# A change to a kernel

A Trainium2 kernel in raw Bass. Each change is traced through the code before it is run; then its result is given, and at the end why.

## The inputs

The reference program's inputs, by name, type and shape:

~~~text
x: float32 [4, 512, 256]
ctx_2048: float32 [4, 1601, 512]
mask_BxS2_if0: int32 [4, 1601]
L0_xattn_W_in: float32 [256, 256]
L0_xattn_b_in: float32 [256]
L0_xattn_g_res: float32 [256]
L0_xattn_g_init: float32 [512]
L0_ffn_gate_w: float32 [256, 8]
L0_ffn_w1: float32 [8, 256, 1024]
L0_ffn_w3: float32 [8, 256, 1024]
L0_ffn_w2: float32 [8, 1024, 256]
~~~

## The kernel

This version passes the check below. Parts that the changes do not touch are left out, as marked.

~~~python
import math
from contextlib import ExitStack
import numpy as np
import concourse.bass as bass
from concourse import mybir
P = 128
B, S, D = 4, 512, 256
S2, CD = 1601, 512
E, F = 8, 1024
T = B * S
TPB = S // P
PAIRS = TPB // 2
KD, KF = D // P, F // P
HALF = F // 2
# ... lines 15 to 17 left out
STEP_PAIRS = BLOCKS // 2
TABLE = 2 + 2 * STEP_PAIRS + 3
Q = 32
NQ = P // Q
PREV_BIT = 3
F_OWN, F_CHUNK, F_BOTH, F_LOAD1, F_LOAD3, F_LOAD2, F_RUN = (1 << n for n in range(6, 13))
CHUNK_BIT, LONE_BIT = 13, 14
# ... lines 25 to 30 stand in the diff
KH = KF // 2
def build(nc, x, ctx, lens, w_in, b_in, g_res, g_init, gate_w, w1, w3, w2, out):
    f32, f32r, bf16, f16 = mybir.dt.float32, mybir.dt.float32r, mybir.dt.bfloat16, mybir.dt.float16
# ... lines 34 to 38 left out
    a, c = float(np.exp(-dt)), float(np.exp(logp))
    decay = [c * a ** k for k in range(P) if c * a ** k >= float(np.finfo(np.float32).tiny)]
    stack = ExitStack()
    with stack:
        def sb(name, shape, dtype, on=stack):
            return on.enter_context(nc.sbuf_tensor(name, shape, dtype))
        def sem(name):
            return stack.enter_context(nc.semaphore(name))
# ... lines 47 to 53 left out
        tri_b, ones_b, ident_b = (sb(n, [P, P], bf16) for n in ("tri_b", "ones_b", "ident_b"))
        decayT = sb("decayT", [P, 2 * P], f32)
        iota_f = sb("iota_f", [P, P], f32)
        iota_b = sb("iota_b", [P, P], bf16)
        ids_f = sb("ids_f", [P, T // P + 1], f32)
        neg_half = sb("neg_half", [P, 2 * TPB], f32)
        win = sb("win", [P, KD, D], f32)
        gres = sb("gres", [P, KD], f32)
        gate = sb("gate", [P, KD, E], f32)
        ginit = sb("ginit", [P, D], f32)
        bin_ = sb("bin", [P, D], f32)
        zeros = sb("zeros", [P, D], f32)
        UP = 2 * KD * F
        RAW = UP + KF * D
        raw = sb("raw", [P, 2, RAW], f32)
        raw_up = raw[:, :, 0:UP].rearrange("p s (m k f) -> p s m k f", m=2, k=KD)
        raw_dn = raw[:, :, UP:RAW].rearrange("p s (k d) -> p s k d", k=KF)
        raw_chunk = raw[:, :, :].rearrange("p s (m c) -> p (s m) c", m=3)
# ... lines 72 to 77 stand in the diff
        gact = sb("gact", [P, F], f32)
        hmul = sb("hmul", [P, F], f32)
        dep, hp = (t[:, :].rearrange("p (j d) -> p j d", d=D) for t in (gact, hmul))
        with ExitStack() as early:
            sb("first_slot", [P, 2, RAW], f32, early)
# ... lines 83 to 100 stand in the diff
        vin = sb("vin", [P, 2 * TPB], f32)
        rs = sb("rs", [P, 2, 2 * TPB], f32)
        nb1 = sb("nb1", [P, TPB], f32)
# ... lines 104 to 118 left out
        base = sb("base", [P, E], f32)
# ... lines 120 to 131 left out
        idx_all = sb("idx_all", [P, TABLE], i32)
        widx_all = sb("widx_all", [P, TABLE], i32)
        NBC = B * CH
        with ExitStack() as early:
            ln_i = sb("ln_i", [P, B, CH], i32, early)
            ln_f = sb("ln_f", [P, 4, B, CH], f32, early)
            keep = sb("keep", [P, 4 * NBC], f32, early)
            ln_s = sb("ln_s", [P, 4, B, CH], f32, early)
            ln_c = sb("ln_c", [P, 4, NBC], i32, early)
            ln_t = sb("ln_t", [P, NBC], i32, early)
            ln_b = sb("ln_b", [P, 4, NBC], i32, early)
            ln_v = sb("ln_v", [P, 8, NBC], f32, early)
            ln_p = sb("ln_p", [P, 3, NBC], i32, early)
        with ExitStack() as early:
# ... lines 146 to 153 stand in the diff
        nblk = sb("nblk", [P, E], f32)
        cum = sb("cum", [P, E], f32)
        start = sb("start", [P, E], f32)
        stepm = sb("stepm", [P, 4, E], f32)
        steps = sb("steps", [P, 4], f32)
        low = sb("low", [P, 4], f32)
# ... lines 160 to 162 left out
        table = sb("table", [1, TABLE], i32)
# ... lines 164 to 168 left out
        xblk = sb("xblk", [P, 2, D], f32)
        xT_hi = sb("xT_hi", [P, 2, KD, P], f32r)
        xT_lo = sb("xT_lo", [P, 2, KD, P], f32r)
        yblk = sb("yblk", [P, 2, D], f32)
        iota_i = yblk[:, 0, 0:P].bitcast(i32)
        ids_i = yblk[:, 1, 0:T // P + 1].bitcast(i32)
        bank = [stack.enter_context(nc.psum_tensor(f"bank{n}", [P, HALF], f32)) for n in range(8)]
        pT, pH, pD = bank[0:2], bank[2:4], bank[4:6]
        p_logit = bank[7][:, 192:192 + TPB * E]
# ... lines 178 to 184 stand in the diff
        p_word = bank[4][0:1, 0:TABLE]
        p_win = bank[2]
        p_gate, p_lin = [bank[0], bank[2]], [bank[1], bank[3]]
        p_hT = bank[4:6]
# ... lines 189 to 197 stand in the diff
            lohot_ready hi_step wturn_mm wturn_ready w_rows list_mm idx_step fields_ready word_ready word_mm
            blocks_ready bf16_ready idx_ready z_rows tbl_step table_ready
            raw_first raw_ready hi_ready lo_first lo_ready x1_rows added_rows
# ... lines 201 to 209 left out
        blk_in = [sem(f"blk_in{q}") for q in range(2)]
        wtok_in = [sem(f"wtok_in{q}") for q in range(2)]
# ... lines 212 to 217 stand in the diff
            if m < 2:
                cols = slice((n & 1) * HALF, (n & 1) * HALF + HALF)
# ... lines 220 to 239 left out
        def settle(eng):
            eng.sem_inc(s[f"settled_{'pool' if eng is nc.gpsimd else 'sp'}"], 1)
# ... lines 242 to 261 left out
        def split_hi(act, raw3, m):
            act.activation(split_chunk[:, ds(raw3 * 2 + m, 1)], raw_chunk[:, ds(raw3 + m, 1)], ACT.Copy)\
# ... lines 264 to 270 left out
        def _(sp):
            sp.wait_ge(s["keep_ready"], 1)
            sp.dma_start(ln_i[0:FULL, :, :], lens[:, 0:FULL * CH].rearrange("b (p c) -> p b c", c=CH))\
              .then_inc(s["lens_in"], 16)
# ... lines 275 to 281 stand in the diff
                  .then_inc(x_in[b], 16)
            load_x(0)
            load_ctx(0)
            sp.dma_start(ginit[:, :], g_init[0:D].unsqueeze(0).broadcast_to([P, D])).then_inc(s["small_in"], 16)
            sp.dma_start(bin_[:, :], b_in.unsqueeze(0).broadcast_to([P, D])).then_inc(s["small_in"], 16)
            sp.dma_start(win[:, :, :], w_in.rearrange("(k p) n -> p k n", p=P)).then_inc(s["small_in"], 16)
# ... lines 288 to 308 stand in the diff
                sp.wait_ge(s["z_ready"], TPB * (b + 1))
                sp.dma_start(z_dram[b * S:(b + 1) * S, :].rearrange("(j p) d -> p j d", p=P), z[:, b % 2])\
# ... lines 311 to 319 stand in the diff
            x1_out(0)
            dep_out(3)
# ... lines 322 to 330 left out
            sp.wait_ge(s["wturn_ready"], 1)
            sp.dma_start(w_dram.rearrange("(n p) o -> n (p o)", p=P), w_turned[:, :]).then_inc(s["w_rows"], 16)
            sp.wait_ge(s["table_ready"], 1)
            def exchange(i, q, half):
                for part in range(2):
                    sp.wait_ge(s["swap_ready"], 2 * i + part + 1)
                    if after(i, 2):
                        settle(sp)
                        sp.wait_ge(swapped[q][part], 16 * half)
# ... lines 340 to 342 left out
                for part in range(2):
                    sp.wait_ge(parked[q][part], 16 * (half + 1))
                    if after(i, 2):
                        settle(sp)
                        sp.wait_ge(s[f"hT{part}lo_ready"], i - 1)
# ... lines 348 to 354 left out
            for q in range(2):
                for part in range(2):
                    sp.wait_ge(swapped[q][part], ((less_two + 3 - q) >> 1) * 16)
                    settle(sp)
        @block.gpsimd
        def _(pool):
# ... lines 361 to 363 left out
            pool.iota(iota_i, pattern=[[1, P]], base=0, channel_multiplier=0).then_inc(s["affine_step"], 1)
            pool.iota(ids_i, pattern=[[P, T // P + 1]], base=1, channel_multiplier=1)\
# ... lines 366 to 368 left out
            pool.affine_select(out=ident[:, :], in_=ident[:, :], compare_op=ALU.not_equal, fill=1.0,
                               base=0, pattern=[[-1, P]], channel_multiplier=1).then_inc(s["consts"], 1)
            pool.affine_select(out=tri[:, :], in_=tri[:, :], compare_op=ALU.is_gt, fill=0.0,
                               base=0, pattern=[[1, P]], channel_multiplier=-1).then_inc(s["consts"], 1)
            for k, v in enumerate(decay):
                if k:
                    pool.wait_ge(s["affine_step"], 6 + k)
# ... lines 376 to 381 stand in the diff
                    pool.dma_start(out[T + a:T + a + n, :], zeros[0:n, :]).then_inc(s["added_rows"], 16)
            def pow1(b):
                pool.wait_ge(s["vin_ready"], 2 * (b + 1))
                pool.tensor_tensor(rs[:, b % 2], vin[:, :], neg_half[:, :], ALU.pow).then_inc(s["rs_ready"], 1)
            def gather(b):
                pool.wait_ge(s["plug_ready"], 1)
                pool.wait_ge(dep_rows[b], 16)
                if b >= 2:
                    pool.wait_ge(s["xd_ready"], b - 1)
                for j in range(TPB):
                    n = b * TPB + j
                    pool.indirect_dma_start(dg[:, b % 2, j, :], None, depool_dram[b][:, :],
# ... lines 394 to 407 left out
            gather(2)
            pow2(1)
# ... lines 410 to 415 stand in the diff
                settle(pool)
                pool.indirect_dma_start(xblk[:, q, :], None, z_dram[:, :],
# ... lines 418 to 425 left out
            def add_rows(i, q):
# ... lines 427 to 430 left out
                pool.indirect_dma_start(out[:, :], bass.IndirectOffsetOnAxis(ap=itok[:, q:q + 1], axis=0),
                                        yblk[:, q, :], None, compute_op=ALU.add).then_inc(s["added_rows"], 16)
# ... lines 433 to 435 left out
            pool.wait_ge(s["sq_ready"], B * TPB)
# ... lines 437 to 480 left out
                settle(pool)
        @block.scalar
# ... lines 483 to 493 stand in the diff
                for j in range(TPB):
                    if b >= 1:
                        act.wait_ge(s["tn_ready"], TPB * b)
                    act.activation(hn[:, j, :], x_all[:, b * TPB + j, :], ACT.Identity,
                                   scale=rs[:, b % 2, TPB + j:TPB + j + 1], bias=nb1[:, j:j + 1])\
                       .then_inc(s["hn_ready"], 1)
            def transposed_first(b):
                if b >= 2:
                    act.wait_ge(s["hmm_ready"], TPB * (b - 1))
                for n in range(PAIRS):
                    act.wait_ge(s["tn_ready"], b * TPB + 2 * n + 2)
                    act.activation(pair(hnT[b % 2], n), pT[n][:, :], ACT.Copy)\
                       .then_inc(s["hnT_ready"], 1)
# ... lines 507 to 514 left out
            def transposed_second(b):
                if b >= 1:
                    act.wait_ge(s["logit_mm"], b)
                for n in range(PAIRS):
                    act.wait_ge(s["tz_ready"], b * TPB + 2 * n + 2)
                    act.activation(pair(zT, n), pT[n][:, :], ACT.Copy)\
# ... lines 521 to 523 left out
                act.activation(egap[:, :], gap[:, :], ACT.Exp).then_inc(s["egap_ready"], 1)
            def first_hi(m):
# ... lines 526 to 538 stand in the diff
            norm_second(0)
            transposed_second(0)
# ... lines 541 to 554 left out
            act.activation(w_turned[:, :], p_wT, ACT.Copy).then_inc(s["wturn_ready"], 1)
# ... lines 556 to 559 left out
            def xT(i, q):
                act.wait_ge(s["xT_done"], i + 1)
                act.activation(xT_hi[:, q], p_xT, ACT.Copy).then_inc(s["xThi_ready"], 1)
# ... lines 563 to 576 left out
            def y(i, q, count):
                act.wait_ge(s["y_done"], i + 2)
                act.wait_ge(s["added_rows"], OUT_INIT + 16 * (i - 1))
                act.wait_ge(wtok_in[q], 16 * count)
                act.activation(yblk[:, q, :], p_y, ACT.Copy, scale=wtok[:, q:q + 1]).then_inc(s["y_ready"], 1)
# ... lines 582 to 614 left out
        def _(dve):
# ... lines 616 to 618 left out
            dve.memset(keep[:, :].rearrange("p (n c) -> p n c", c=CH)[:, :, 0:1], 0.0).then_inc(s["keep_ready"], 1)
            dve.memset(zeros[:, :], 0.0).then_inc(s["pad_ready"], 1)
            dve.memset(base[:, :], 0.0).then_inc(s["base_step"], 1)
            dve.memset(ones[:, :], 1.0).then_inc(s["bf16_ready"], 1)
            dve.memset(ones_b[:, :], 1.0).then_inc(s["bf16_ready"], 1)
            dve.wait_ge(s["affine_step"], 5)
            dve.tensor_copy(iota_f[:, :], iota_i).then_inc(s["iota_ready"], 1)
# ... lines 626 to 632 stand in the diff
            dve.wait_ge(s["consts"], 2)
            dve.tensor_copy(tri_b[:, :], tri[:, :]).then_inc(s["bf16_ready"], 1)
# ... lines 635 to 640 stand in the diff
                dve.wait_ge(s["keep_ready"], 3)
                dve.tensor_copy(ln_f[:, :, :, :], ln_i[:, :, :].bitcast(u8).rearrange("p b (c k) -> p k b c", k=4))\
                   .then_inc(s["bytes_ready"], 1)
                dve.wait_ge(s["bytes_ready"], 1)
                dve.tensor_tensor_scan(ln_s[:, :, :, :].rearrange("p k b c -> p (k b c)"), keep[:, :],
                                       ln_f[:, :, :, :].rearrange("p k b c -> p (k b c)"), 0.0, ALU.mult, ALU.add)\
                   .then_inc(s["scan_ready"], 1)
                dve.wait_ge(s["prefix_ready"], 1)
                dve.tensor_tensor(ln_c[:, :, :].rearrange("p k (b c) -> p (k b) c", c=CH),
                                  ln_s[:, :, :, :].rearrange("p k b c -> p (k b) c"),
                                  p_prefix.unsqueeze(2).broadcast_to([P, 4 * B, CH]), ALU.add)\
                   .then_inc(s["carry_step"], 1)
                n = 1
                for k in range(4):
                    dve.wait_ge(s["carry_step"], n)
                    dve.tensor_scalar(ln_b[:, k, :], ln_c[:, k, :], 255, None, ALU.bitwise_and)\
                       .then_inc(s["carry_step"], 1)
                    n += 1
                    if k < 3:
                        dve.tensor_scalar(ln_t[:, :], ln_c[:, k, :], 8, None, ALU.logical_shift_right)\
                           .then_inc(s["carry_step"], 1)
                        dve.wait_ge(s["carry_step"], n + 1)
                        dve.tensor_tensor(ln_c[:, k + 1, :], ln_c[:, k + 1, :], ln_t[:, :], ALU.add)\
                           .then_inc(s["carry_step"], 1)
                        n += 2
                idx, lo_i, hi_i = (ln_p[:, n_, :] for n_ in range(3))
                dve.wait_ge(s["carry_step"], n)
                dve.scalar_tensor_tensor(low, ln_b[:, 1, :], 256.0, ln_b[:, 0, :], ALU.mult, ALU.add)\
                   .then_inc(s["carry_step"], 1)
                dve.scalar_tensor_tensor(high, ln_b[:, 3, :], 256.0, ln_b[:, 2, :], ALU.mult, ALU.add)\
                   .then_inc(s["carry_step"], 1)
                dve.wait_ge(s["carry_step"], n + 2)
                dve.tensor_scalar(lowok, low, float(S), None, ALU.is_le).then_inc(s["carry_step"], 1)
                dve.tensor_scalar(lowneg, low, float(65536 + 1 - S), None, ALU.is_ge).then_inc(s["carry_step"], 1)
                dve.tensor_scalar(idx, low, float(S - 1), None, ALU.add).then_inc(s["carry_step"], 1)
                dve.wait_ge(s["carry_step"], n + 5)
# ... lines 677 to 706 stand in the diff
                dve.tensor_scalar(plugf[:, :, :].rearrange("p b j -> p (b j)"), p_plug, -1.0, 0.0, ALU.add, ALU.max)\
                   .then_inc(s["bmask_ready"], 1)
                dve.wait_ge(s["bmask_ready"], 2)
                dve.tensor_scalar(plugi[:, :], plugf[:, :, :].rearrange("p b j -> p (b j)"), float(S2 - 1), None,
                                  ALU.min).then_inc(s["plug_ready"], 1)
            def stats_first(b):
                dve.wait_ge(x_in[b], 16)
                for j in range(TPB):
                    dve.bn_stats(st1[:, j, :], x_all[:, b * TPB + j, :]).then_inc(s["st1_ready"], 1)
# ... lines 716 to 718 left out
                dve.wait_ge(s["sq_ready"], TPB * (b + 1))
                if b >= 1:
                    dve.wait_ge(s["rs_ready"], b)
                dve.tensor_scalar(vin[:, 0:TPB], sumsq[:, b % 2, :], 1.0 / CD, EPS_RMS, ALU.mult, ALU.add)\
                   .then_inc(s["vin_ready"], 1)
                dve.wait_ge(s["mv1_ready"], TPB * (b + 1))
                dve.tensor_scalar(vin[:, TPB:2 * TPB], mv1[:, :, 1], 1.0 + EPS_RMS, EPS_LN * EPS_RMS,
                                  ALU.mult, ALU.add).then_inc(s["vin_ready"], 1)
            def norm_first(b):
                dve.wait_ge(s["rs_ready"], b + 1)
                if b >= 1:
                    dve.wait_ge(s["hn_ready"], TPB * b)
                dve.scalar_tensor_tensor(nb1[:, :], mv1[:, :, 0], -1.0, rs[:, b % 2, TPB:2 * TPB],
                                         ALU.mult, ALU.mult).then_inc(s["nb1_ready"], 1)
                dve.wait_ge(ctx_in[b], 16)
                if b == 0:
                    dve.wait_ge(s["small_in"], 16 * 5)
# ... lines 736 to 742 stand in the diff
                    dve.wait_ge(dep_rows[b - 1], 16)
                for n in range(PAIRS):
                    dve.wait_ge(s["depmm_ready"], b * TPB + 2 * n + 2)
# ... lines 746 to 764 stand in the diff
                    dve.bn_aggr(mv2[:, j, :], st2[:, j, :]).then_inc(s["mv2_ready"], 1)
                dve.wait_ge(s["mv2_ready"], TPB * (b + 1))
                if b >= 1:
                    dve.wait_ge(s["z_ready"], TPB * b)
                dve.tensor_scalar(vin2[:, :], mv2[:, :, 1], EPS_LN, None, ALU.add).then_inc(s["vin2_ready"], 1)
            def norm_second(b):
                dve.wait_ge(s["rs2_ready"], b + 1)
                dve.scalar_tensor_tensor(nb2[:, :], mv2[:, :, 0], -1.0, rs2[:, :], ALU.mult, ALU.mult)\
                   .then_inc(s["nb2_ready"], 1)
            rows_made = [0]
            def next_rows(count):
# ... lines 776 to 804 left out
            def choices(b):
                dve.wait_ge(s["topf_ready"], b + 1)
                dve.tensor_tensor(oh[:, :, tiles_of(b), :], iota_f[:, 0:E].unsqueeze(1).unsqueeze(1)
                                  .broadcast_to([P, 2, TPB, E]),
                                  topf[:, :, :].unsqueeze(3).broadcast_to([P, 2, TPB, E]),
                                  ALU.is_equal).then_inc(s["oh_ready"], 1)
# ... lines 811 to 901 left out
            def scale_win():
                dve.wait_ge(s["small_in"], 16 * 5)
                dve.wait_ge(s["wT_ready"], 1)
                for k in range(KD):
                    dve.tensor_scalar(win[:, k, :], p_win[:, k * D:(k + 1) * D], gres[:, k:k + 1], None, ALU.mult)\
# ... lines 907 to 938 stand in the diff
            next_rows(6)
            norm_second(3)
# ... lines 941 to 945 left out
            count = [0]
            def tbl(ins, rows=0):
                count[0] += 1
                ins.then_inc(s["tbl_step"], 1)
                next_rows(rows)
                dve.wait_ge(s["tbl_step"], count[0])
            dve.wait_ge(s["base_step"], 1 + B)
            dve.wait_ge(s["bf16_ready"], 4 + FIELDS)
            tbl(dve.tensor_scalar(n_i[:, :], base[:, :], float(P - 1), None, ALU.add), 1)
            tbl(dve.tensor_scalar(n_i[:, :], n_i[:, :], 7, None, ALU.logical_shift_right), 1)
# ... lines 956 to 962 stand in the diff
            tbl(dve.tensor_reduce(blk_v, startm, AX.X, ALU.add), 1)
            tbl(dve.tensor_tensor(blk_v, blk_v, rank_hi[:, :, :].rearrange("p r j -> p (r j)"), ALU.add))
            next_rows(2)
            halves = [slice(r * B * TPB, (r + 1) * B * TPB) for r in range(2)]
            full3 = [P, B * TPB, TABLE]
            for r, half in enumerate(halves):
                dve.tensor_tensor(hi_eq[:, half, :], iota_f[:, 0:TABLE].unsqueeze(1).broadcast_to(full3),
                                  blk[:, r, :].unsqueeze(2).broadcast_to(full3), ALU.is_equal)\
# ... lines 971 to 978 left out
            dve.scalar_tensor_tensor(unused[:, :], number[:, :], 0.0, ids_f[:, B * TPB:B * TPB + 1]
                                     .broadcast_to([P, TABLE]), ALU.is_equal, ALU.mult).then_inc(s["idx_step"], 1)
# ... lines 981 to 985 left out
            dve.tensor_scalar(blocks_i[:, :], cum[0:1, E - 1:E], -2.0, None, ALU.add).then_inc(s["blocks_ready"], 1)
# ... lines 987 to 989 left out
            dve.tensor_scalar(last_, cum[:, :], at, None, ALU.is_equal).then_inc(s["fields_ready"], 1)
# ... lines 991 to 995 left out
            dve.tensor_reduce(steps[:, :], stepm[:, :, :], AX.X, ALU.add).then_inc(s["fields_ready"], 1)
# ... lines 997 to 1002 left out
            dve.tensor_scalar(f_e, e_, float(E - 1), None, ALU.min).then_inc(s["fields_ready"], 1)
            dve.tensor_scalar(f_before, e_before, float(E - 1), None, ALU.min).then_inc(s["fields_ready"], 1)
            dve.tensor_scalar(low2, e_, float(E - 2), None, ALU.is_le).then_inc(s["fields_ready"], 1)
            dve.tensor_scalar(low3, e_, float(E - 3), None, ALU.is_le).then_inc(s["fields_ready"], 1)
            dve.tensor_scalar(f_run, cum[:, E - 1:E], at, None, ALU.is_ge).then_inc(s["fields_ready"], 1)
            dve.tensor_scalar(f_lone, e_, e_before, 2.0, ALU.subtract, ALU.is_ge).then_inc(s["fields_ready"], 1)
            dve.wait_ge(s["fields_ready"], 12)
            dve.tensor_scalar(f_own, j_, 0.0, None, ALU.is_equal).then_inc(s["fields_ready"], 1)
# ... lines 1011 to 1127 left out
                meta(i, q)
            less_two = blocks_less_two(dve)
            over_steps(dve, step)
# ... lines 1131 to 1158 stand in the diff
                    mm = pe.transpose(pT[j // 2][:, (j % 2) * D + k * P:(j % 2) * D + (k + 1) * P],
                                      src[:, j, k * P:(k + 1) * P], ident[:, :])
                mm.then_inc(signal, 1)
            def depool(b):
                if b == 0:
                    pe.wait_ge(s["affine_step"], 6 + len(decay))
                if b >= 1:
                    pe.wait_ge(s["dep_ready"], PAIRS * b)
                for j in range(TPB):
                    pe.wait_ge(s["hp_ready"], b * TPB + j + 1)
                    acc = pD[j // 2][:, (j % 2) * D:(j % 2 + 1) * D]
                    mm = pe.matmul(acc, decayT[:, 0:P], hp[:, j, :], start=True, stop=(j == 0))
                    if j:
                        mm = pe.matmul(acc, decayT[:, P:2 * P], hp[:, j - 1, :], start=False, stop=True)
                    mm.then_inc(s["depmm_ready"], 1)
            def turned(b):
                if 1 <= b <= 2:
                    pe.wait_ge(s["hnT_ready"], PAIRS * b)
                elif b > 2:
                    pe.wait_ge(s["zT_ready"], PAIRS * (b - 2))
                for j in range(TPB):
                    pe.wait_ge(s["hn_ready"], b * TPB + j + 1)
                    transposes(hn, j, s["tn_ready"])
            def through_win(b):
# ... lines 1183 to 1189 stand in the diff
                        mm = pe.matmul(pH[j // 2][:, (j % 2) * D:(j % 2 + 1) * D],
                                       hnT[b % 2][:, j, k * P:(k + 1) * P], win[:, k, :],
                                       start=(k == 0), stop=(k == KD - 1))
                    mm.then_inc(s["hmm_ready"], 1)
            def router(b):
                pe.wait_ge(s["hnT_ready"], PAIRS * min(b + 3, B))
                if b >= 1:
                    pe.wait_ge(s["zT_ready"], PAIRS * b)
# ... lines 1198 to 1200 left out
            def logits_of(b):
                if b >= 1:
                    pe.wait_ge(s["logit_ready"], b)
                for j in range(TPB):
                    pe.wait_ge(s["zT_ready"], b * PAIRS + j // 2 + 1)
                    for k in range(KD):
                        mm = pe.matmul(p_logit[:, j * E:(j + 1) * E], zT[:, j, k * P:(k + 1) * P], gate[:, k, :],
                                       start=(k == 0), stop=(k == KD - 1))
                mm.then_inc(s["logit_mm"], 1)
            def ranks(b):
# ... lines 1211 to 1214 left out
                for j in range(TPB - 1):
                    more = TPB - 1 - j
                    pe.matmul(p_rank.rearrange("p (j e) -> p j e", e=E)[:, j + 1:TPB, :], ones_b[:, :],
                              picked[:, j:j + 1, :].broadcast_to([P, more, E]), start=False, stop=(j == TPB - 2))
                for j in range(TPB):
                    mm = pe.matmul(p_total, ones_b[:, :], picked[:, j, :], start=(j == 0), stop=(j == TPB - 1))
                mm.then_inc(s["rank_mm"], 1)
# ... lines 1222 to 1225 left out
            def lists():
                for r in range(2):
                    pe.wait_ge(s["hi_step"], r + 1)
                    for n in range(r * B * TPB, (r + 1) * B * TPB):
# ... lines 1230 to 1255 stand in the diff
            through_win(1)
            router(0)
            turned(3)
            logits_of(0)
            through_win(2)
# ... lines 1261 to 1263 left out
            through_win(3)
# ... lines 1265 to 1267 left out
            pe.wait_ge(s["pad_ready"], 1)
# ... lines 1269 to 1275 left out
            pe.wait_ge(s["lohot_ready"], N_LIST)
# ... lines 1277 to 1280 left out
            pe.matmul(p_word, word[:, :], ident[:, 0:TABLE], start=True, stop=True).then_inc(s["word_mm"], 1)
            keep_clock(3)
            def three(acc, x_hi, x_lo, w_hi, w_lo, start, stop):
                for n, (xp, wp) in enumerate(((x_hi, w_hi), (x_hi, w_lo), (x_lo, w_hi))):
                    for out_, w_ in zip(acc, wp):
                        mm = pe.matmul(out_, xp, w_, start=start and n == 0, stop=stop and n == 2)
                return mm
            def xT(i, q, half):
                pe.wait_ge(blk_in[q], 16 * (half + 1))
                for k in range(KD):
                    mm = pe.transpose(p_xT[:, k * P:(k + 1) * P], xblk[:, q, k * P:(k + 1) * P], ident[:, :])
                mm.then_inc(s["xT_done"], 1)
            def up(slot, q, part):
# ... lines 1294 to 1296 left out
                for k in range(KD):
                    mm = three((p_gate[part][:, :], p_lin[part][:, :]), xT_hi[:, q, k, :], xT_lo[:, q, k, :],
                               weights(up_hi, k), weights(up_lo, k), k == 0, k == KD - 1)
                mm.then_inc(s[f"up{part}_done"], 1)
            def hT_last(part):
                pe.wait_ge(s["drainperm_ready"], part + 1)
                for k in range(KF // 2):
                    f0 = (part * KF // 2 + k) * P
                    mm = pe.transpose(p_hT[part][:, k * P:(k + 1) * P], gact[:, f0:f0 + P], ident[:, :])
                mm.then_inc(s[f"th{part}_done"], 1)
            def down(i, q, e, slot, ready, counts):
# ... lines 1308 to 1310 left out
                for k in range(KF):
# ... lines 1312 to 1314 left out
                    mm = three((p_y,), hT_hi[:, q, k, :], hT_lo[:, q, k, :], w_hi, w_lo, k == 0, k == KF - 1)
# ... lines 1316 to 1349 left out
def kernel(**inputs):
# ... lines 1351 to 1356 left out
    for name in _INS:
        a = _np.ascontiguousarray(inputs[name])
        arrays[f"in_{name}"] = a
        args.append(nc.dram_tensor(f"in_{name}", a.shape, _mybir.dt.from_np(a.dtype), kind="ExternalInput").ap())
    args.append(nc.dram_tensor("out_0", (T + P, D), _mybir.dt.float32, kind="ExternalOutput").ap())
# ... lines 1362 to 1364 left out
~~~

## The check

Each version is built for the chip and then run in the instruction-level simulator with its race detector on. The run must end, and the outputs must be finite and agree with the reference within bounds. A version can fail by a data race, a semaphore race, a deadlock, NaN or inf, wrong values, a read of memory that it has not written, or a refusal by the build. The simulator fills memory that was never written with NaN and refuses most reads of bytes that still belong to an earlier tile.

## Change 1, to the kernel above

~~~diff
--- before.py
+++ after.py
@@ -25,6 +25,8 @@
 FIELDS = 11
 OUT_INIT = 48
 CH = -(-S2 // P)
+LO = 32
+HI, NA = S // LO, P // LO
 FULL = S2 // CH
 PIECES = 4
 RAW_SEM = 16 * 3 * PIECES
@@ -72,6 +74,8 @@
         with ExitStack() as early:
             batch = sb("batch", [P, 4, TPB, D], f32, early)
             hn, hnT, zT = batch[:, 0], [batch[:, 1], batch[:, 2]], batch[:, 3]
+            upto = zT[0:LO, 0:NA // 2, :].rearrange("p j d -> p (j d)").rearrange("p (a t) -> p a t", a=NA)
+            upto_b = zT[0:LO, NA // 2, :].bitcast(bf16).rearrange("p (a t) -> p a t", a=NA)
             N_LIST = 2 * B * TPB
         hT = sb("hT", [P, 2, 2, KF, P], f32r)
         hT_hi, hT_lo = hT[:, 0], hT[:, 1]
@@ -83,18 +87,19 @@
             x_all = sb("x_all", [P, B * TPB, D], f32, early)
             ctx_sb = sb("ctx_sb", [P, 2, TPB, CD], f32, early)
             z = sb("z", [P, 2, TPB, D], f32, early)
-            onehot_lo = sb("onehot_lo", [P, 2, CH, P], bf16, early)
+            onehots = sb("onehots", [P, B * CH * (LO + HI)], bf16, early)
             lo_hot = ctx_sb[:, :, :, :].rearrange("p q j d -> p (q j d)")[:, 0:N_LIST * P // 2].bitcast(f16)\
                 .rearrange("p (n c) -> p n c", c=P)
-            early_rows = onehot_lo[:, :, :, :].rearrange("p q k t -> p (q k t)")
-            hi_eq = early_rows[:, 0:N_LIST * TABLE].bitcast(f16).rearrange("p (n c) -> p n c", c=TABLE)
-            startm = early_rows[:, N_LIST * TABLE:N_LIST * (TABLE + 2 * E)].bitcast(f32)\
+            pos_lo = onehots[:, 0:B * CH * LO].rearrange("p (n c) -> p n c", c=LO)
+            pos_hi = onehots[:, B * CH * LO:B * CH * (LO + HI)].rearrange("p (n c) -> p n c", c=HI)
+            hi_eq = onehots[:, 0:N_LIST * TABLE].bitcast(f16).rearrange("p (n c) -> p n c", c=TABLE)
+            startm = onehots[:, N_LIST * TABLE:N_LIST * (TABLE + 2 * E)].bitcast(f32)\
                 .rearrange("p (n e) -> p n e", e=E)
         split = sb("split", [P, 2, 2, RAW], f32r)
         up_hi, up_lo = (split[:, :, n, 0:UP].rearrange("p s (m k f) -> p s m k f", m=2, k=KD) for n in range(2))
         split_chunk = split[:, :, :, :].rearrange("p s n (m c) -> p (s n m) c", m=3)
         dn_hi, dn_lo = (split[:, :, n, UP:RAW].rearrange("p s (k d) -> p s k d", k=KF) for n in range(2))
-        iota_m8 = sb("iota_m8", [P, TPB], f32)
+        iota_less = sb("iota_less", [P, HI], f32)
         sumsq = sb("sumsq", [P, 2, TPB], f32)
         st1 = sb("st1", [P, TPB, 6], f32)
         mv1 = sb("mv1", [P, TPB, 2], f32)
@@ -146,8 +151,7 @@
             dg = sb("dg", [P, 2, TPB, D], f32, early)
         swap_in = sb("swap_in", [P, 2, 2, NQ, KH, Q], f32)
         swap_out = sb("swap_out", [P, 2, 2, NQ, KH, Q], f32)
-        onehot_hi = sb("onehot_hi", [P, NBC, TPB], bf16)
-        bmask = sb("bmask", [P, B, TPB], bf16)
+        bmask = sb("bmask", [LO, B, TPB, NA], bf16)
         plugf = sb("plugf", [P, B, TPB], f32)
         plugi = sb("plugi", [P, B * TPB], i32)
         n_i = sb("n_i", [P, E], i32)
@@ -178,7 +182,7 @@
         p_rank = bank[6][:, 64:64 + TPB * E]
         p_total = bank[6][:, 128:128 + E]
         p_prefix = bank[7][:, 0:4 * B]
-        p_count = bank[7][:, 64:64 + B * TPB]
+        p_count = bank[7][0:LO, 64:64 + B * HI]
         p_plug = bank[7][:, 128:128 + B * TPB]
         p_idx = bank[7][:, 256:256 + TABLE]
         p_wT = bank[5][0:2 * B * TPB, 0:P]
@@ -189,9 +193,9 @@
         p_xT = bank[6][:, 0:D]
         p_y = bank[7][:, 0:D]
         names = """lens_in small_in consts keep_ready bytes_ready iota_ready wT_ready scan_ready prefix_ready
-            carry_step onehot_ready count_ready bmask_ready plugmm_ready plug_ready gw_ready pad_ready
+            carry_step onehot_ready count_ready bmask_ready upto_ready plugmm_ready plug_ready gw_ready pad_ready
             ids_ready base_step affine_step sq_ready st1_ready mv1_ready vin_ready rs_ready nb1_ready
-            hn_ready tn_ready hnT_ready hp_ready depmm_ready dep_ready hmm_ready xd_ready x1_ready
+            hn_ready tn_ready hnT_ready hp_ready depmm_ready dep_ready hmm_ready xd_ready xh_ready
             st2_ready mv2_ready vin2_ready rs2_ready nb2_ready z_ready tz_ready zT_ready logit_mm
             logit_ready top_ready topi_ready topf_ready gap_ready egap_ready den_ready
             wts_ready oh_ready picked_ready rank_mm posf_ready posm_ready rank_ready
@@ -212,6 +216,10 @@
         parked = [[sem(f"parked{q}_{part}") for part in range(2)] for q in range(2)]
         swapped = [[sem(f"swapped{q}_{part}") for part in range(2)] for q in range(2)]
         block = stack.enter_context(nc.Block(no_gpsimd_drain=True))
+        def ctx_of(b):
+            if b < 2:
+                return ctx_sb[:, b]
+            return raw[:, 1, (b - 2) * TPB * CD:(b - 1) * TPB * CD].rearrange("p (j d) -> p j d", d=CD)
         def pair(t, n):
             return t[:, 2 * n:2 * n + 2, :].rearrange("p j d -> p (j d)")
         def raw_piece(eng, e, slot, signal, m, n):
@@ -275,7 +283,7 @@
             sp.dma_start(ln_i[FULL:FULL + 1, :, 0:S2 - FULL * CH],
                          lens[:, FULL * CH:S2].unsqueeze(0)).then_inc(s["lens_in"], 16)
             def load_ctx(b):
-                sp.dma_start(ctx_sb[:, b % 2], ctx[b, 0:S, :].rearrange("(j p) d -> p j d", p=P))\
+                sp.dma_start(ctx_of(b), ctx[b, 0:S, :].rearrange("(j p) d -> p j d", p=P))\
                   .then_inc(ctx_in[b], 16)
             def load_x(b):
                 sp.dma_start(x_all[:, b * TPB:(b + 1) * TPB, :], x[b].rearrange("(j p) d -> p j d", p=P))\
@@ -288,21 +296,16 @@
             with nc.allow_non_contiguous_dma(reason="256 elements"):
                 sp.dma_start(gres[:, :], g_res.rearrange("(k p) -> p k", p=P)).then_inc(s["small_in"], 16)
             sp.dma_start(gate[:, :, :], gate_w.rearrange("(k p) n -> p k n", p=P)).then_inc(s["small_in"], 16)
-            load_x(1)
-            load_ctx(1)
-            load_x(2)
-            load_x(3)
+            for b in range(1, B):
+                load_ctx(b)
+                load_x(b)
             sp.wait_ge(s["pad_ready"], 1)
             sp.dma_start(z_dram[T:T + P, :], zeros[:, :]).then_inc(s["z_rows"], 16)
-            def next_ctx(b):
-                sp.wait_ge(s["hp_ready"], TPB * (b - 1))
-                sp.wait_ge(s["sq_ready"], TPB * (b - 1))
-                load_ctx(b)
             def dep_out(b):
                 sp.wait_ge(s["dep_ready"], PAIRS * (b + 1))
                 sp.dma_start(depool_dram[b].rearrange("(j p) d -> p j d", p=P), dep).then_inc(dep_rows[b], 16)
             def x1_out(b):
-                sp.wait_ge(s["x1_ready"], PAIRS * (b + 1))
+                sp.wait_ge(s["xd_ready"], b + 1)
                 sp.dma_start(out[b * S:(b + 1) * S, :].rearrange("(j p) d -> p j d", p=P),
                              x_all[:, b * TPB:(b + 1) * TPB, :]).then_inc(s["x1_rows"], 16)
             def z_rows_out(b):
@@ -311,9 +314,7 @@
                   .then_inc(z_out[b], 16)
             def first_weights(m):
                 raw_load(sp, 0, 0, s["raw_first"], (m,))
-            next_ctx(2)
             dep_out(0)
-            next_ctx(3)
             dep_out(1)
             dep_out(2)
             first_weights(0)
@@ -376,6 +377,11 @@
                 pool.affine_select(out=decayT[:, :], in_=decayT[:, :], compare_op=ALU.not_equal, fill=v,
                                    base=-k, pattern=[[1, 2 * P]], channel_multiplier=-1)\
                     .then_inc(s["affine_step"], 1)
+            pool.memset(upto, 1.0).then_inc(s["upto_ready"], 1)
+            pool.wait_ge(s["upto_ready"], 1)
+            pool.affine_select(out=upto, in_=upto, compare_op=ALU.is_ge, fill=0.0,
+                               base=0, pattern=[[-LO, NA], [1, P]], channel_multiplier=-1)\
+                .then_inc(s["upto_ready"], 1)
             def pad_out():
                 pool.wait_ge(s["pad_ready"], 1)
                 for a, n in ((0, P // 2), (P // 2, P // 4), (P * 3 // 4, P // 4)):
@@ -410,6 +416,8 @@
             gather(3)
             pow2(2)
             pow2(3)
+            pool.wait_ge(s["sq_ready"], B * TPB)
+            pool.wait_ge(s["hp_ready"], B * TPB)
             raw_load(pool, 1, 1, s["raw_ready"])
             def block_rows(i, q):
                 pool.wait_ge(s["gidx_ready"], i + 1)
@@ -483,11 +491,13 @@
         def _(act):
             def squares(b):
                 act.wait_ge(ctx_in[b], 16)
+                if b >= 2:
+                    act.wait_ge(s["vin_ready"], 2 * (b - 1))
                 for j in range(TPB):
                     n = b * TPB + j
                     if n >= 2:
                         act.wait_ge(s["sq_ready"], n - 1)
-                    act.activation(xblk[:, n % 2, :].bitcast(bf16), ctx_sb[:, b % 2, j, :], ACT.Square,
+                    act.activation(xblk[:, n % 2, :].bitcast(bf16), ctx_of(b)[:, j, :], ACT.Square,
                                    accum_out=sumsq[:, b % 2, j:j + 1]).then_inc(s["sq_ready"], 1)
             def norm_first(b):
                 act.wait_ge(s["nb1_ready"], b + 1)
@@ -526,13 +536,15 @@
                 act.wait_ge(s["raw_first"], RAW_SEM)
                 split_hi(act, 0, m)
             squares(0)
+            act.wait_ge(s["upto_ready"], 2)
+            act.activation(upto_b, upto, ACT.Copy).then_inc(s["upto_ready"], 1)
+            squares(1)
             norm_first(0)
-            squares(1)
+            squares(2)
             transposed_first(0)
-            squares(2)
             norm_first(1)
+            squares(3)
             transposed_first(1)
-            squares(3)
             norm_first(2)
             transposed_first(2)
             norm_first(3)
@@ -626,7 +638,7 @@
             dve.tensor_copy(ids_f[:, :], ids_i).then_inc(s["ids_ready"], 1)
             dve.wait_ge(s["iota_ready"], 1)
             dve.tensor_copy(iota_b[:, :], iota_f[:, :]).then_inc(s["iota_ready"], 1)
-            dve.tensor_scalar(iota_m8[:, :], iota_f[:, 0:TPB], -8.0, None, ALU.add).then_inc(s["iota_ready"], 1)
+            dve.tensor_scalar(iota_less[:, :], iota_f[:, 0:HI], -float(HI), None, ALU.add).then_inc(s["iota_ready"], 1)
             for n, value in enumerate((1, 1 << PREV_BIT, F_OWN, F_CHUNK, F_BOTH, F_LOAD1, F_LOAD3, F_LOAD2, F_RUN,
                                        1 << CHUNK_BIT, 1 << LONE_BIT)):
                 dve.memset(weights[:, n:n + 1], float(value)).then_inc(s["bf16_ready"], 1)
@@ -635,6 +647,7 @@
             dve.tensor_copy(ident_b[:, :], ident[:, :]).then_inc(s["bf16_ready"], 1)
             dve.wait_ge(s["ids_ready"], 1)
             dve.tensor_scalar(minus_ids[:, :], ids_f[:, :], -1.0, None, ALU.mult).then_inc(s["ids_ready"], 1)
+            lengths_done = []
             low, high, lowok, lowneg, ok0, ok1, ok, hif = (ln_v[:, n_, :] for n_ in range(8))
             def lengths():
                 dve.wait_ge(s["lens_in"], 32)
@@ -677,30 +690,28 @@
                 dve.scalar_tensor_tensor(ok0, high, 0.0, lowok, ALU.is_equal, ALU.mult).then_inc(s["carry_step"], 1)
                 dve.scalar_tensor_tensor(ok1, high, 65535.0, lowneg, ALU.is_equal, ALU.mult)\
                    .then_inc(s["carry_step"], 1)
-                dve.tensor_scalar(lo_i, idx, P - 1, None, ALU.bitwise_and).then_inc(s["carry_step"], 1)
-                dve.tensor_scalar(hi_i, idx, 7, TPB - 1, ALU.logical_shift_right, ALU.bitwise_and)\
+                dve.tensor_scalar(lo_i, idx, LO - 1, None, ALU.bitwise_and).then_inc(s["carry_step"], 1)
+                dve.tensor_scalar(hi_i, idx, LO.bit_length() - 1, HI - 1, ALU.logical_shift_right, ALU.bitwise_and)\
                    .then_inc(s["carry_step"], 1)
                 dve.wait_ge(s["carry_step"], n + 9)
                 dve.tensor_tensor(ok, ok0, ok1, ALU.add).then_inc(s["carry_step"], 1)
                 dve.tensor_copy(low, lo_i).then_inc(s["carry_step"], 1)
                 dve.wait_ge(s["carry_step"], n + 11)
-                dve.scalar_tensor_tensor(hif, ok, -8.0, hi_i, ALU.mult, ALU.add).then_inc(s["carry_step"], 1)
-                dve.wait_ge(s["carry_step"], n + 12)
+                dve.scalar_tensor_tensor(hif, ok, -float(HI), hi_i, ALU.mult, ALU.add).then_inc(s["carry_step"], 1)
+                lengths_done.append(n + 12)
+            def position_low():
+                full3 = [P, NBC, LO]
                 dve.wait_ge(s["iota_ready"], 3)
-                dve.tensor_tensor(onehot_hi[:, :, :], iota_m8[:, :].unsqueeze(1).broadcast_to([P, NBC, TPB]),
-                                  hif.unsqueeze(2).broadcast_to([P, NBC, TPB]), ALU.is_equal)\
-                   .then_inc(s["onehot_ready"], 1)
-            def position(b):
-                if b >= 2:
-                    dve.wait_ge(s["count_ready"], b - 1)
-                for k in range(CH):
-                    n = b * CH + k
-                    ins = dve.tensor_scalar(onehot_lo[:, b % 2, k, :], iota_b[:, :], low[:, n:n + 1], None,
-                                            ALU.is_equal)
-                ins.then_inc(s["onehot_ready"], 1)
+                dve.tensor_tensor(pos_lo, iota_f[:, 0:LO].unsqueeze(1).broadcast_to(full3),
+                                  low.unsqueeze(2).broadcast_to(full3), ALU.is_equal).then_inc(s["onehot_ready"], 1)
+            def position_high():
+                full3 = [P, NBC, HI]
+                dve.wait_ge(s["carry_step"], lengths_done[0])
+                dve.tensor_tensor(pos_hi, iota_less[:, :].unsqueeze(1).broadcast_to(full3),
+                                  hif.unsqueeze(2).broadcast_to(full3), ALU.is_equal).then_inc(s["onehot_ready"], 1)
             def plugs():
-                dve.wait_ge(s["count_ready"], B)
-                dve.tensor_scalar(bmask[:, :, :].rearrange("p b j -> p (b j)"), p_count, 0.5, None, ALU.is_gt)\
+                dve.wait_ge(s["count_ready"], 1)
+                dve.tensor_scalar(bmask[:, :, :, :].rearrange("p b j a -> p (b j a)"), p_count, 0.5, None, ALU.is_gt)\
                    .then_inc(s["bmask_ready"], 1)
             def plugs_end():
                 dve.wait_ge(s["plugmm_ready"], 1)
@@ -736,7 +747,7 @@
                 if b >= 1:
                     dve.wait_ge(s["depmm_ready"], TPB * b)
                 for j in range(TPB):
-                    dve.scalar_tensor_tensor(hp[:, j, :], ctx_sb[:, b % 2, j, 0:D], rs[:, b % 2, j:j + 1],
+                    dve.scalar_tensor_tensor(hp[:, j, :], ctx_of(b)[:, j, 0:D], rs[:, b % 2, j:j + 1],
                                              ginit[:, :], ALU.mult, ALU.mult).then_inc(s["hp_ready"], 1)
             def depooled(b):
                 if b >= 1:
@@ -746,19 +757,20 @@
                     dve.tensor_tensor(dep[:, 2 * n:2 * n + 2, :], pD[n][:, :].rearrange("p (j d) -> p j d", d=D),
                                       bin_[:, :].unsqueeze(1).broadcast_to([P, 2, D]), ALU.add)\
                        .then_inc(s["dep_ready"], 1)
+            def through_added(b):
+                dve.wait_ge(s["hn_ready"], TPB * (b + 1))
+                xb = x_all[:, b * TPB:(b + 1) * TPB, :]
+                for n in range(PAIRS):
+                    dve.wait_ge(s["hmm_ready"], b * TPB + 2 * n + 2)
+                    dve.tensor_tensor(pair(xb, n), pair(xb, n), pH[n][:, :], ALU.add).then_inc(s["xh_ready"], 1)
             def second(b):
                 dve.wait_ge(dg_in[b], 16 * TPB)
-                dve.wait_ge(s["hn_ready"], TPB * (b + 1))
+                dve.wait_ge(s["xh_ready"], PAIRS * (b + 1))
                 flat = x_all[:, b * TPB:(b + 1) * TPB, :].rearrange("p j d -> p (j d)")
                 dve.tensor_tensor(flat, flat, dg[:, b % 2].rearrange("p j d -> p (j d)"), ALU.add)\
                    .then_inc(s["xd_ready"], 1)
                 dve.wait_ge(s["xd_ready"], b + 1)
-                xb = x_all[:, b * TPB:(b + 1) * TPB, :]
-                for n in range(PAIRS):
-                    dve.wait_ge(s["hmm_ready"], b * TPB + 2 * n + 2)
-                    dve.tensor_tensor(pair(xb, n), pair(xb, n), pH[n][:, :], ALU.add).then_inc(s["x1_ready"], 1)
-                for j in range(TPB):
-                    dve.wait_ge(s["x1_ready"], b * PAIRS + j // 2 + 1)
+                for j in range(TPB):
                     dve.bn_stats(st2[:, j, :], x_all[:, b * TPB + j, :]).then_inc(s["st2_ready"], 1)
                 dve.wait_ge(s["st2_ready"], TPB * (b + 1))
                 for j in range(TPB):
@@ -907,32 +919,34 @@
                        .then_inc(s["gw_ready"], 1)
             lengths()
             stats_first(0)
-            position(0)
+            position_low()
             norm_first(0)
-            position(1)
+            position_high()
             stats_first(1)
-            position(2)
             depooled(0)
+            scale_win()
+            plugs()
             norm_first(1)
-            position(3)
+            plugs_end()
             stats_first(2)
             depooled(1)
-            plugs()
-            scale_win()
-            plugs_end()
             norm_first(2)
             stats_first(3)
             depooled(2)
             norm_first(3)
+            through_added(0)
             second(0)
             depooled(3)
             norm_second(0)
+            through_added(1)
             second(1)
             norm_second(1)
+            through_added(2)
             route(0)
             second(2)
             places_beside_route(0)
             norm_second(2)
+            through_added(3)
             second(3)
             dve.wait_ge(s["hp_ready"], B * TPB)
             dve.wait_ge(s["sq_ready"], B * TPB)
@@ -956,7 +970,7 @@
             tbl(dve.tensor_scalar(nblk[:, :], n_i[:, :], 1.0, None, ALU.max), 1)
             tbl(dve.tensor_tensor_scan(cum[:, :], ones[:, 0:E], nblk[:, :], 0.0, ALU.mult, ALU.add), 1)
             tbl(dve.tensor_tensor(start[:, :], cum[:, :], nblk[:, :], ALU.subtract), 1)
-            dve.wait_ge(s["count_ready"], B)
+            dve.wait_ge(s["count_ready"], 1)
             tbl(dve.tensor_tensor(startm, oh[:, :, :, :].rearrange("p r j e -> p (r j) e"),
                                   start[:, :].unsqueeze(1).broadcast_to([P, N_LIST, E]), ALU.mult))
             blk_v = blk[:, :, :].rearrange("p r j -> p (r j)")
@@ -1131,28 +1145,35 @@
             at_end(dve, less_two, drain)
         @block.tensor
         def _(pe):
+            def keep_clock(count):
+                for _ in range(count):
+                    pe.matmul(bank[0][:, :], ones_b[:, :], zeros[:, :].bitcast(bf16), start=True, stop=True)
             def prefix():
                 pe.wait_ge(s["consts"], 2)
                 pe.wait_ge(s["scan_ready"], 1)
                 pe.matmul(p_prefix, tri[:, :], ln_s[:, :, :, CH - 1].rearrange("p k b -> p (k b)"),
                           start=True, stop=True).then_inc(s["prefix_ready"], 1)
-            def boundaries(b):
-                pe.wait_ge(s["onehot_ready"], b + 2)
-                for k in range(CH):
-                    mm = pe.matmul(p_count[:, b * TPB:(b + 1) * TPB], onehot_lo[:, b % 2, k, :],
-                                   onehot_hi[:, b * CH + k, :], start=(k == 0), stop=(k == CH - 1))
+            def boundaries():
+                pe.wait_ge(s["onehot_ready"], 2)
+                for b in range(B):
+                    for k in range(CH):
+                        n = b * CH + k
+                        mm = pe.matmul(p_count[:, b * HI:(b + 1) * HI], pos_lo[:, n, :], pos_hi[:, n, :],
+                                       start=(k == 0), stop=(k == CH - 1))
                 mm.then_inc(s["count_ready"], 1)
             def plugs():
                 pe.wait_ge(s["bmask_ready"], 1)
+                pe.wait_ge(s["upto_ready"], 3)
                 pe.wait_ge(s["bf16_ready"], 4 + FIELDS)
-                flat = bmask[:, :, :].rearrange("p b j -> p (b j)")
-                pe.matmul(p_plug, tri_b[:, :], flat, start=True, stop=False)
-                pe.matmul(p_plug, ident_b[:, :], flat, start=False, stop=False)
+                for a in range(NA):
+                    pe.matmul(p_plug, upto_b[:, a, :], bmask[:, :, :, a].rearrange("p b j -> p (b j)"),
+                              start=(a == 0), stop=False)
                 for j in range(TPB - 1):
                     more = TPB - 1 - j
-                    mm = pe.matmul(p_plug.rearrange("p (b j) -> p b j", j=TPB)[:, :, j + 1:TPB], ones_b[:, :],
-                                   bmask[:, :, j:j + 1].broadcast_to([P, B, more]),
-                                   start=False, stop=(j == TPB - 2))
+                    for a in range(NA):
+                        mm = pe.matmul(p_plug.rearrange("p (b j) -> p b j", j=TPB)[:, :, j + 1:TPB], ones_b[0:LO, :],
+                                       bmask[:, :, j:j + 1, a].broadcast_to([LO, B, more]),
+                                       start=False, stop=(j == TPB - 2 and a == NA - 1))
                 mm.then_inc(s["plugmm_ready"], 1)
             def transposes(src, j, signal):
                 for k in range(KD):
@@ -1183,7 +1204,7 @@
                 if b == 0:
                     pe.wait_ge(s["gw_ready"], KD)
                 else:
-                    pe.wait_ge(s["x1_ready"], PAIRS * b)
+                    pe.wait_ge(s["xh_ready"], PAIRS * b)
                 for j in range(TPB):
                     pe.wait_ge(s["hnT_ready"], b * PAIRS + j // 2 + 1)
                     for k in range(KD):
@@ -1230,26 +1251,24 @@
                         mm = pe.matmul(p_idx, lo_hot[:, n, :], hi_eq[:, n, :],
                                        start=(n == 0), stop=(n == N_LIST - 1))
                 mm.then_inc(s["list_mm"], 1)
-            def keep_clock(count):
-                for _ in range(count):
-                    pe.matmul(bank[0][:, :], ones_b[:, :], zeros[:, :].bitcast(bf16), start=True, stop=True)
             prefix()
+            pe.wait_ge(s["pad_ready"], 1)
+            pe.wait_ge(s["bf16_ready"], 2)
+            keep_clock(18)
             pe.wait_ge(s["small_in"], 16 * 5)
             for k in range(KD):
                 for m in range(KD):
                     mm = pe.transpose(p_win[:, k * D + m * P:k * D + (m + 1) * P], win[:, m, k * P:(k + 1) * P],
                                       ident[:, :])
             mm.then_inc(s["wT_ready"], 1)
-            boundaries(0)
+            keep_clock(8)
             depool(0)
+            boundaries()
             turned(0)
-            boundaries(1)
-            boundaries(2)
+            plugs()
             depool(1)
-            boundaries(3)
+            through_win(0)
             turned(1)
-            plugs()
-            through_win(0)
             depool(2)
             turned(2)
             depool(3)
~~~

### Trace

1. Hunks in diff order.
- Constants `LO=32`, `HI=16`, `NA=4`.
- `upto` and `upto_b` are views in `zT`.
- `onehots` replaces `onehot_lo`, carrying `pos_lo`, `pos_hi`, `hi_eq`, `startm`. `iota_less` is [P,16]. `onehot_hi` goes and `bmask` becomes [32,4,4,4].
- `p_count` is bank 7, partitions 0-31, columns 64-127.
- `upto_ready` is added and `xh_ready` replaces `x1_ready`.
- `ctx_of` puts batches 2 and 3 in `raw[:, 1]`. SP loads them with no wait, and `next_ctx` is removed.
- Pool builds `upto` and waits before `raw_load(pool, 1, 1, ...)`.
- ACT copies `upto_b`, reorders `squares` and gains a `vin_ready` wait.
- DVE splits the one-hots, adds `through_added` and reorders its calls.
- PE gets one `boundaries()`, a new `plugs`, more `keep_clock` and a new order.

2. Sizes. `CH`=13 and NBC=52. `onehots` holds 52*48=2496 bf16, 4992 B against 6656 B before. `pos_lo` takes 0:1664 and `pos_hi` 1664:2496. `startm` ends at 32*(TABLE+16), so TABLE must be at most 62. The `BLOCKS` line is left out. With 4096 choices over 128 rows plus at most 8 partial blocks, about 40 blocks give TABLE 45, ending at 1952. `iota_leess` in name aside, `iota_less` adds 48 B and `bmask` 96 B, while `onehot_hi` frees 416 B. Space shrinks.

3. Overlay of `batch`: 4*4*256*4=16384 B, and `hT` is 2*2*8*128*4=16384 B, so `gact` and `hmul` lie clear of `zT`. `upto` is rows 0-1 of `zT`, 512 floats as 4x128. `upto_b` is row 2 bitcast to 512 bf16, disjoint from the source.

4. Can `zT` be rewritten while `upto_b` is in use? The writer is `transposed_second(0)`, behind `tz_ready`. The z transposes come from PE after `plugs()` in program order, and the Trainium skill's TensorE page says matmuls complete in program order. `tz_ready` therefore implies the `upto_b` reads ended. The `upto` read by ACT precedes `upto_ready` 3, which PE awaited.

5. `upto_ready`: memset gives 1, Pool waits 1, the select gives 2, ACT waits 2, its copy gives 3, PE waits 3. Each count has one possible source.

6. Arithmetic. The select keeps 1 where -32a + t - p >= 0, so `upto[p,a,t]` means 32a+p <= t, which equals the strict `tri` plus `ident`. Position 200: lo = 8, hi = 6, so j=1 and a=2, 128+64+8=200. `bmask` flattens (j a) as hi, matching `p_count[:, b*16+hi]`. `hif` is hi-16 when ok and hi otherwise; `iota_less` covers -16..-1, so invalid entries match nothing. `LO.bit_length()-1` is 5. Later tiles add all four a through `ones_b[0:LO, :]`. Values agree.

7. PSUM bits. Bank 7 groups of `boundaries` run one at a time: b=0 uses columns 64-79, b=3 112-127, 13 matmuls each. A later start clears bits, not data. In `plugs`, a=0 starts over all 16 columns and the rest add. K=32 operands both start at partition 0, giving one row tile. DVE reads `p_count` before `bmask_ready`, and PE writes `p_plug` after it. `p_prefix` is read before `onehot_ready` can reach 2. The next bank 7 write, `logits_of(0)`, needs z, whose `nb2` follows `plugs_end` on DVE. No collision.

8. `lengths` waits `carry_step` n+11 before issuing `hif`, so `low` is complete for `position_low`. `position_high` waits n+12. The `ln_*` bytes total 6864 and lie under `dg`; is `dg` written too early? `gather` waits `plug_ready`, which comes after both one-hots on DVE.

9. `ctx_of`: RAW=6144 floats, batches 2 and 3 take 0:2048 and 2048:4096 of slot 1. The first other writer is `raw_load(pool, 1, 1, ...)`, now behind `sq_ready` 16 and `hp_ready` 16, covering all ACT and DVE readers. `first_weights` uses slot 0. The bodies of `raw_piece` and `raw_load` are partly left out.

10. `sumsq[:, b%2]` reuse: `squares(2)` waits `vin_ready` 2, `squares(3)` waits 4, each after the DVE read. For `rs`, `pow1(2)` needs `vin_ready` 6 from `stats_first(2)`, which follows `norm_first(1)` and its `hn_ready` 4. `pow1(3)` likewise follows `hn_ready` 8. `mv1` is overwritten by `stats_first(b+1)` only after `norm_first(b)`.

11. Deadlock, first trips. DVE: `lengths` needs `prefix_ready`, first on PE. PE `keep_clock(18)` needs `pad_ready` and `bf16_ready` 2, early on DVE. `norm_first(0)` gives `hp_ready` 4, `position_high` gives `onehot_ready` 2, `stats_first(1)` needs `sq_ready` 8, which ACT reaches before `norm_first(0)`. `depooled(0)` needs PE `depool(0)`; `scale_win` needs `wT_ready`, earlier on PE; DVE `plugs` needs `boundaries`. `norm_first(1)` needs `hn_ready` 4 and `depmm_ready` 4. `plugs_end` needs PE `turned(0)` and `plugs`, both satisfiable.

12. Middle: `stats_first(2)` needs `sq_ready` 12, issued before ACT blocks in `transposed_first(0)`. PE `depool(1)` needs `dep_ready` 2; `through_win(0)` needs `gw_ready` 2 and `hnT_ready` 2. `stats_first(3)` needs `sq_ready` 16, before `transposed_first(1)`. `depool(3)` needs `dep_ready` 6 from `depooled(2)`.

13. Does `through_added(2)` before `route(0)` close a cycle? It needs `hmm_ready` 12 from `through_win(2)`, behind `router(0)`, `turned(3)`, `logits_of(0)`. These need z of batch 0 (after `norm_second(0)`), `hn_ready` 16 and `zT_ready` 2. `logits_of(0)` has no `logit_ready` wait. `through_win(2)` needs `xh_ready` 4 from `through_added(1)`. No cycle. `through_added(3)` stands directly before `second(3)`, where the same `hmm_ready` 16 was awaited.

14. x update: `through_added` waits for `hn_ready`, then adds pH. `second` waits `xh_ready` 2(b+1), adds `dg`, and its `bn_stats` wait `xd_ready`. `x1_out` waits `xd_ready` b+1, the last write. PE reuse of pH waits `xh_ready` 2b. Only rounding order changes.

15. Banks 0 and 2: the early `keep_clock` bursts write bank 0 before `turned(0)` and have no reader. `p_win` in bank 2 is read by DVE before `gw_ready` 2, then `through_win(0)` writes. `zeros` and `ones_b` are initialised by the two waits. `startm` reuses `onehots` behind `count_ready` 1, now the single increment.

16. Correction to step 2: the name meant there is `iota_less`; its size stands. No fault was found. The riskiest new access is the context data in `raw[:, 1]`, closed by `pool.wait_ge(s["hp_ready"], B * TPB)` with its `sq_ready` twin. Residual risk lies in left-out lines. The forecast is a pass.

Verdict before the run: it passes the check (chance of passing: 88 in 100).

### Result

The version passed the check. It also gave the right result on a Trainium2 chip.

## Why change 1 passed

A near version failed with a data race:

~~~text
RaceCondition: Single-core race (core 0)
WRITE(dg) without proper synchronization with prior op READ(ln_b) which is DVE instruction #39, but this WRITE is only synchronized with DVE instructions through #0.
Prior Instruction I-2853 : DVE TensorScalarPtr wait:S[carry_step]>=11 out=[dt.float32@ln_v_set:[[416, 128], [1, 52]]] in=[dt.int32@ln_b_set+52:[[208, 128], [1, 52]], 256, dt.int32@ln_b_set:[[208, 128], [1, 52]]] op0=AluOpType.mult reverse0=False op1=AluOpType.add reverse1=False apply_transpose=False is_tensor_scalar_addr=False is_scalar_tensor_tensor=True is_tensor_tensor_scan=False negate_second_output=False  update:S[carry_step]++1
[cut]
~~~

From that version to this one:

~~~diff
--- before.py
+++ after.py
@@ -75,4 +75,6 @@
             batch = sb("batch", [P, 4, TPB, D], f32, early)
             hn, hnT, zT = batch[:, 0], [batch[:, 1], batch[:, 2]], batch[:, 3]
+            upto = zT[0:LO, 0:NA // 2, :].rearrange("p j d -> p (j d)").rearrange("p (a t) -> p a t", a=NA)
+            upto_b = zT[0:LO, NA // 2, :].bitcast(bf16).rearrange("p (a t) -> p a t", a=NA)
             N_LIST = 2 * B * TPB
         hT = sb("hT", [P, 2, 2, KF, P], f32r)
@@ -148,6 +150,4 @@
         with ExitStack() as early:
             dg = sb("dg", [P, 2, TPB, D], f32, early)
-            upto = dg[0:LO, 1, 0:NA // 2, :].rearrange("p j d -> p (j d)").rearrange("p (a t) -> p a t", a=NA)
-            upto_b = dg[0:LO, 1, NA // 2, :].bitcast(bf16).rearrange("p (a t) -> p a t", a=NA)
         swap_in = sb("swap_in", [P, 2, 2, NQ, KH, Q], f32)
         swap_out = sb("swap_out", [P, 2, 2, NQ, KH, Q], f32)
~~~

The easiest place to break was the home of the new scratch `upto` and `upto_b`. Pool fills `upto` near its start with `pool.memset(upto, 1.0)`, and no printed wait there orders it after the DVE `lengths()` work.

In the near version both views lay in `dg[0:LO, 1, ...]`. `dg` reuses the bytes of the released `ln_*` tensors, 6864 B of its 8192 B per partition. Slot 1 starts at byte 4096. Laid one after another, `ln_b` takes about bytes 3750 to 4600 and `ln_v` follows, so the two uses overlap. The message reports WRITE(dg) against the DVE read of `ln_b` (#39), with the write synchronized only through DVE #0. The writer is likely the Pool memset; the message does not name it.

The passing version takes both views from `zT[0:LO, ...]`, inside `batch`, away from `ln_*`. The later user of `zT` is ACT's `transposed_second(0)`. It waits for `tz_ready`, which PE raises after its `plugs()` matmuls have read `upto_b`, and the Trainium skill's TensorE page says matmuls complete in program order. ACT's own read of `upto` comes before `upto_ready` 3, which those matmuls await. `gather` still writes `dg`, but it waits for `plug_ready`.

The deciding rule comes from the message: a write to shared bytes must be synchronized with an earlier read by another engine.

The trace in hindsight. The forecast was right. Steps 3, 4 and 8 decide it together: `upto` and `upto_b` sit in `zT`, the later `zT` writer is ordered behind `plugs()`, and the 6864 B of `ln_*` lie under `dg`, whose gather waits for `plug_ready`. The trace did not join these into the point that an early Pool write must stay off the `ln_*` bytes, and it named the context data in `raw[:, 1]` as riskiest instead. Step 2 guessed TABLE at 45 from a left-out `BLOCKS`, and step 9 rested on partly left-out `raw_load` lines. The simulator pass leaves no race reported there, and the chip run gave the right result.

To carry over. When early scratch is placed inside a buffer that overlays released tensors, list every tensor under those bytes and check that the first scratch write is ordered after their last reads and writes, as well as that the later owner is ordered after the scratch.
